# A change to a kernel

A Trainium2 kernel in raw Bass. Each change is traced through the code before it is run; then its result is given, and at the end why.

## The inputs

From the reference program:

~~~python
kernel_name = 'mk_audio_tower_d1_tok_audfeat768_r4_3a4d3a'
~~~

The reference program's inputs, by name, type and shape:

~~~text
x: float32 [8, 750, 192]
L0_tok_w_dw: float32 [192, 1, 7]
L0_tok_b_dw: float32 [192]
L0_tok_w_pw: float32 [192, 192, 1]
L0_tok_b_pw: float32 [192]
L0_tok_gamma: float32 [192]
L0_tok_beta: float32 [192]
L0_attn_w_qkv: float32 [192, 768]
L0_attn_temp: float32 [12, 1]
L0_attn_w_out: float32 [768, 192]
L0_attn_b_out: float32 [192]
L0_ffn_g1: float32 [192]
L0_ffn_b1: float32 [192]
L0_ffn_g2: float32 [192]
L0_ffn_b2: float32 [192]
L0_ffn_Wr: float32 [192]
L0_ffn_br: float32 []
L0_ffn_Wq: float32 [192, 192]
L0_ffn_bq: float32 [192]
L0_ffn_Wk: float32 [192, 192]
L0_ffn_bk: float32 [192]
L0_ffn_Wv: float32 [192, 192]
L0_ffn_bv: float32 [192]
L0_ffn_Wo: float32 [192, 192]
L0_ffn_bo: float32 [192]
L0_ffn_Wm: float32 [192, 192]
L0_ffn_bm: float32 [192]
L0_ffn_W1: float32 [192, 768]
L0_ffn_bf1: float32 [768]
L0_ffn_W2: float32 [768, 192]
L0_ffn_bf2: float32 [192]
~~~

## The kernel

This version passes the check below. Parts that the changes do not touch are left out, as marked.

~~~python
import concourse.bass as bass
from concourse import mybir
from contextlib import ExitStack
B, S, D, K = 8, 750, 192, 7
N = S // 2
P, T = 125, 3
C, CT = 96, 2
H1, IT = 12, 6
KF = N // 2 + 1
KL = D // 2 + 1
DV = D + 2
NE = N + 1
SEL = int(round(0.15 * N))
Q = 64
# ... lines 15 to 17 left out
        self.sem, self.per_batch = sem, per_batch
    def of(self, b, j=None):
        return self.sem, b * self.per_batch + (self.per_batch if j is None else j)
    def before(self, b, j=None):
        j = self.per_batch if j is None else j
        return self.sem, b * self.per_batch + (j - self.per_batch)
def audio_tower(nc, dram, out):
    fp32, bf16, fp32r = mybir.dt.float32, mybir.dt.bfloat16, mybir.dt.float32r
    ALU, ACT, AX = mybir.AluOpType, mybir.ActivationFunctionType, mybir.AxisListType
    with ExitStack() as ctx:
        def sb(name, shape, dt=fp32):
            return ctx.enter_context(nc.sbuf_tensor(name, shape, dt))
        def signal(name, per_batch=1):
            return Signal(ctx.enter_context(nc.semaphore(name)), per_batch)
# ... lines 32 to 36 left out
        ident = sb("ident_sb", [128, 128])
        rows = sb("rows_sb", [P, 8, D])
        w_qkv = sb("w_qkv_sb", [128, 4, IT * 128], fp32r)
        temp = sb("temp_sb", [128, IT])
        head_mask = sb("head_mask_sb", [128, IT, 32])
# ... lines 42 to 50 stand in the diff
        q_mask = sb("q_mask_sb", [C, 2])
        parity = sb("parity_sb", [C, 2])
        pair = sb("pair_sb", [128, 32])
        fold = sb("fold_sb", [128, Q])
        later = sb("later_sb", [P, P])
        slot = sb("slot_sb", [Q, 1])
        w_1 = sb("w_1_sb", [128, 4, IT * 128], fp32r)
# ... lines 58 to 63 stand in the diff
        res_q = sb("res_q", [P, T, D])
        zed = sb("zed", [P, T, D])
        n2T = sb("n2T", [128, 3, NE], fp32r)
# ... lines 67 to 78 left out
        ln1, ln2, ln3, ln5 = (norm_buffers(n) for n in (1, 2, 3, 5))
# ... lines 80 to 87 left out
        pi_high = sb("pi_high", [128, NE], fp32r)
        pi_parts = sb("pi_parts", [128, NE], fp32r)
        u = w_sq
        junk = sb("junk", [128, 2, NE])
        dots = sb("dots", [128, IT])
        natt = sb("natt", [128, IT])
# ... lines 94 to 106 stand in the diff
        nsT = sb("nsT", [C + 1, CT, Q + 1])
        msel = sb("msel", [Q, D])
        qb = sb("qb", [C, CT, 2, Q])
        nmax = sb("nmax", [128, IT])
# ... lines 111 to 128 stand in the diff
        w_1_32 = w_qkv32
        res_f = sb("res_f", [P, T, D])
        y_out = res_f
        xb = ctx.enter_context(nc.psum_tensor("xb", [128, 2, 512], fp32))
        yb = ctx.enter_context(nc.psum_tensor("yb", [128, 2, 512], fp32))
        zb = ctx.enter_context(nc.psum_tensor("zb", [128, 4, 512], fp32))
# ... lines 135 to 140 left out
        head_in = signal("head_in", 16)
        rest_in = signal("rest_in", 16)
        w_1_in = signal("w_1_in", 16)
        consts = signal("consts")
        pads, highs, lows = signal("pads"), signal("highs"), signal("lows")
        dw_first, dw_done = signal("dw_first", CT), signal("dw_done", CT * (K - 1))
        dw_part, dw_begun = signal("dw_part", CT * (K - 1) * (T - 1)), signal("dw_begun", CT * (T - 1))
        pw_ready, relu_done, pool_done = signal("pw_ready", T), signal("relu_done", T), signal("pool_done", T)
# ... lines 149 to 160 left out
        o_ready = signal("o_ready", 2)
# ... lines 162 to 170 stand in the diff
        sb_ready, less_done, eq_done = signal("sb_ready"), signal("less_done", T), signal("eq_done", T)
# ... lines 172 to 174 left out
        ns_ready, ns_done = signal("ns_ready"), signal("ns_done")
        q_ready, qb_done = signal("q_ready"), signal("qb_done")
        ms_ready, ms_done = signal("ms_ready"), signal("ms_done")
# ... lines 178 to 190 left out
        def tok(t):
            return slice(P * t, P * (t + 1))
        def chan(c):
            return slice(C * c, C * (c + 1))
        def pieces(dst, name, cols=slice(None)):
            dst = dst if isinstance(dst, bass.AP) else dst[:]
            n = dst.shape[0]
            cut = n - n % 16
            src = dram[name]
            return [(dst[r0:r1, cols], src[r0:r1, cols]) for r0, r1 in ((0, cut), (cut, n)) if r1 > r0]
        firsts = pieces(w_pw, "w_pw") + pieces(dw[C:C + 1, 0, :], "ones_row")
        dfts = pieces(dft_n, "dft_n") + pieces(dft_d, "dft_d")
        norms = pieces(ident, "ident") + pieces(rows, "rows", slice(0, 2))
        qkvs = pieces(w_qkv32, "w_qkv")
# ... lines 205 to 222 stand in the diff
            step(2, 1, 0, 3)
            with eng.Fori(3, B - 1) as i:
                step(i, i - 1, i - 2, i + 1)
# ... lines 226 to 233 stand in the diff
            if early(b):
# ... lines 235 to 242 left out
        def first(b):
            return isinstance(b, int) and b == 0
# ... lines 245 to 249 left out
        def _(sp):
# ... lines 251 to 254 left out
            for dst, src in firsts:
                sp.dma_start(dst, src).then_inc(first_in.sem, 16)
            for dst, src in dfts:
                sp.dma_start(dst, src).then_inc(dft_in.sem, 16)
            for dst, src in norms:
                sp.dma_start(dst, src).then_inc(norm_in.sem, 16)
            for dst, src in qkvs:
                sp.dma_start(dst, src).then_inc(qkv_in.sem, 16)
            for dst, src in heads:
                sp.dma_start(dst, src).then_inc(head_in.sem, 16)
# ... lines 265 to 268 left out
            for dst, src in rests:
                sp.dma_start(dst, src).then_inc(rest_in.sem, 16)
            sp.wait_ge(lows.sem, 1)
            sp.dma_start(w_qkv32, dram["w_1"]).then_inc(w_1_in.sem, 16)
# ... lines 273 to 290 left out
            for k, (t0, t1) in enumerate(((0, 2), (2, 3))):
                sp.wait_ge(*y_done.of(B - 1, k + 1))
                sp.dma_start(out[B - 1].rearrange("(t p) d -> p t d", p=P)[:, t0:t1], y_out[:, t0:t1, :]).then_inc(stored.sem, 16)
            sp.wait_ge(stored.sem, 16 * B + 16)
        @block.vector
# ... lines 296 to 303 stand in the diff
                    ins = dve.bn_stats(buffers[0][:, t, :], src[:, t, :])
# ... lines 305 to 312 left out
            def plus_eps(buffers, ve):
                dve.tensor_scalar(buffers[2][:], buffers[1][:, :, 1], EPS, None, ALU.add).then_inc(ve.sem, 1)
            def depthwise(b, k0, k1):
                if b is None:
                    return
                for k in range(k0, k1):
                    for c in range(CT):
# ... lines 320 to 323 left out
                        dve.scalar_tensor_tensor(out=dw[0:C, c, :], in0=x_in[:, c, k:k + S], scalar=w_dw[:, c, k:k + 1],
                                                 in1=dw[0:C, c, :], op0=ALU.mult, op1=ALU.add).then_inc(dw_done.sem, 1)
# ... lines 326 to 341 left out
            def split_low(k):
                weight, high, low = split_parts(k)
                dve.wait_ge(highs.sem, 1 if k == 0 else WEIGHTS)
                dve.tensor_tensor(low, weight, high, ALU.subtract).then_inc(lows.sem, 1)
            def pool_pairs(b):
                if not first(b):
                    dve.wait_ge(*fa_ready.before(b))
                for t in range(T):
                    dve.wait_ge(*relu_done.of(b, t + 1))
                    src = frames(b, t)
# ... lines 352 to 389 left out
            def stacked_low(c, parts, source):
                if c == 0:
                    return dve.tensor_tensor(parts[:, 2, 0:N], source[:, 0:N], parts[:, 0, 0:N], ALU.subtract)
                return dve.tensor_tensor(parts[0:64, 1, 0:N], source[64:128, 0:N], parts[64:128, 1, 0:N], ALU.subtract)
# ... lines 394 to 426 left out
            def token_products(b, j0, j1):
                for j in range(j0, j1):
                    dve.wait_ge(*pib_ready.of(b, j + 1))
                    dve.tensor_tensor(u[:, j, :], w_s[:, j, :], xb[:, j % 2, 0:NE], ALU.mult).then_inc(u_done.sem, 1)
# ... lines 431 to 434 left out
            def dots_of(b, j):
                dve.wait_ge(*u_done.of(b, j + 1))
                dve.tensor_tensor_reduce(out=junk[:, j % 2, 0:N], in0=u[:, j, 0:N], in1=w_s[:, j, 0:N], scale=1.0, scalar=0.0,
                                         op0=ALU.mult, op1=ALU.add, accum_out=dots[:, j:j + 1]).then_inc(dots_done.sem, 1)
            def attention_factors(b, h):
                part = slice(3 * h, 3 * h + 3)
                dve.wait_ge(*dots_done.of(b, 3 * h + 3))
                dve.tensor_tensor(natt[:, part], dots[:, part], u[:, part, N], ALU.mult).then_inc(att_steps.sem, 1)
                dve.wait_ge(*att_steps.of(b, 3 * h + 1))
                dve.tensor_scalar(natt[:, part], natt[:, part], -1.0, -1.0, ALU.mult, ALU.add).then_inc(att_steps.sem, 1)
                dve.wait_ge(*att_steps.of(b, 3 * h + 2))
                dve.reciprocal(natt[:, part], natt[:, part]).then_inc(att_steps.sem, 1)
            def scaled_weights(b):
                if first(b):
                    dve.wait_ge(rest_in.sem, REST)
# ... lines 450 to 452 left out
            def third_norm(b):
                dve.wait_ge(*hb_done.of(b))
                for k, (t0, t1) in enumerate(((0, 2), (2, 3))):
                    dve.wait_ge(*o_ready.of(b, k + 1))
                    dve.tensor_tensor(res[:, t0:t1, :], xb[0:P, k, 0:D * (t1 - t0)].rearrange("p (t d) -> p t d", d=D),
                                      res[:, t0:t1, :], ALU.add).then_inc(h1_done.sem, 1)
                dve.wait_ge(*h1_done.of(b))
                stats(res, ln3, bn3)
                aggregate(b, ln3, bn3, ag3)
                var = ln3[1][:, :, 1]
                dve.tensor_scalar(ve34[:, 0, :], var, EPS, None, ALU.add)
                dve.tensor_scalar(ve34[:, 1, :], var, 1 + EPS, EPS * EPS, ALU.mult, ALU.add).then_inc(ve3.sem, 1)
# ... lines 465 to 477 stand in the diff
                    dve.wait_ge(*h2_done.before(b))
                for t in range(T):
# ... lines 480 to 492 stand in the diff
                for k, (t0, t1) in enumerate(((2, 3), (0, 2))):
                    dve.wait_ge(*v_done.of(b, k + 1))
                    src = zb[0:P, 0:2, DV:DV + D] if k else joined(2)[:, DV:DV + D].unsqueeze(1)
                    dve.tensor_tensor(zed[:, t0:t1, :], src, zed[:, t0:t1, :], ALU.add).then_inc(zm_done.sem, 1)
            def ranks(b):
                dve.wait_ge(*sb_ready.of(b))
# ... lines 499 to 513 stand in the diff
                if not first(b):
                    dve.wait_ge(*mix_ready.before(b))
                dve.tensor_scalar(putT[0:Q, 0:N], xb[0:Q, 1, 0:N], slot[:], None, ALU.is_equal).then_inc(putT_done.sem, 1)
            def unselected_scores(b):
                dve.wait_ge(*sc_copied.of(b))
                dve.scalar_tensor_tensor(out=putT[Q:Q + 1, 0:N], in0=xb[Q:Q + 1, 1, 0:N], scalar=SEL - 0.5, in1=score_row[Q:Q + 1, 0:N],
                                         op0=ALU.is_gt, op1=ALU.mult).then_inc(sc_row_done.sem, 1)
            def pooled_row(b):
                dve.wait_ge(*ms_done.of(b))
                dve.tensor_scalar(pl[Q:Q + 1, 0:1], zb[Q:Q + 1, 3, 256 + D:256 + D + 1], 1e-6, None, ALU.add).then_inc(pl_steps.sem, 1)
                dve.wait_ge(*pl_steps.of(b, 1))
                dve.reciprocal(pl[Q:Q + 1, 1:2], pl[Q:Q + 1, 0:1]).then_inc(pl_steps.sem, 1)
# ... lines 526 to 528 left out
                dve.tensor_scalar(att[Q:Q + 1, :], zb[Q:Q + 1, 3, 256:256 + D], pl[Q:Q + 1, 1:2], None, ALU.mult).then_inc(pl_steps.sem, 1)
# ... lines 530 to 537 left out
            def attention_max(b, j):
# ... lines 539 to 541 left out
                dve.tensor_reduce(nmax[:, j:j + 1], score_bank(j)[:, 0:N], AX.X, ALU.max, negate=True).then_inc(qmax_done.sem, 1)
            def attention_sum(b):
                dve.wait_ge(*prob_done.of(b))
                dve.reciprocal(rsum_p[:], psum_p[:]).then_inc(rsum_done.sem, 1)
# ... lines 546 to 548 left out
                dve.tensor_tensor(spreader[:], rsum_p[:].unsqueeze(2).to_broadcast([128, IT, 32]),
                                  pair[:].unsqueeze(1).to_broadcast([128, IT, 32]), ALU.mult).then_inc(spreader_done.sem, 1)
# ... lines 551 to 594 left out
            def result(b, i):
                if i == 0:
                    dve.wait_ge(*h12_done.of(b))
                t0, t1 = ((0, 2), (2, 3))[i]
                dve.wait_ge(*w2_ready.of(b, i + 1))
                src = (xb if drained(b) else yb)[0:P, i, 0:D * (t1 - t0)].rearrange("p (t d) -> p t d", d=D) if not ends(b) else zb[0:P, t0:t1, 0:D]
                dve.tensor_tensor(y_out[:, t0:t1, :], src,
                                  res_f[:, t0:t1, :], ALU.add).then_inc(y_done.sem, 1)
            def step(p, q, r, w):
# ... lines 604 to 630 left out
                if front:
                    front_input(p)
# ... lines 633 to 639 stand in the diff
                    if j == 2:
                        depthwise(w, *taps[1])
# ... lines 642 to 644 left out
                if front:
                    token_norms(p)
                    if first(p):
                        dve.tensor_copy(head_sel[:], head_sel32).then_inc(consts.sem, 1)
# ... lines 649 to 689 left out
        def _(pool):
# ... lines 691 to 702 stand in the diff
                pool.tensor_tensor(out_[:], in_[:], half3[:] if len(in_.shape) == 3 else half3[:, 0, :], ALU.pow).then_inc(rs.sem, 1)
            def residual(b):
# ... lines 705 to 708 left out
                pool.tensor_tensor(res_f[:], res_q[:], h2[:], ALU.add).then_inc(h12_done.sem, 1)
            def residual_row(b):
# ... lines 711 to 713 left out
                pool.tensor_tensor(res_q[:], res[:], rows[:, 7:8, :].to_broadcast([P, T, D]), ALU.add).then_inc(hz_done.sem, 1)
            def step(p, q, r, w):
                if q is not None:
                    pool.wait_ge(*sc_steps.of(q))
# ... lines 718 to 727 left out
                if p is not None:
# ... lines 729 to 731 left out
                    pool.tensor_tensor(res[:], res[:], rows[:, 2:3, :].to_broadcast([P, T, D]), ALU.add).then_inc(hb_done.sem, 1)
# ... lines 733 to 738 left out
        def _(act):
            def relu(b):
                if not first(b):
                    act.wait_ge(*xhT_ready.before(b))
                for t in range(T):
                    act.wait_ge(*pw_ready.of(b, t + 1))
                    src = frames(b, t)
# ... lines 746 to 763 left out
            def split_high(k):
                weight, high, _ = split_parts(k)
                act.activation(high, weight, ACT.Copy).then_inc(highs.sem, 1)
            def spectrum_parts(b):
# ... lines 768 to 773 left out
                act.activation(fs[:, :, KF:N], xb[0:C, :, 2 * KF - 1:KF:-1], ACT.Copy, scale=-1.0).then_inc(fcs_done.sem, 1)
            def spectrum_sines(b):
                act.wait_ge(*y_ready.of(b, 1))
                act.activation(sines, xb[0:P, 1, 0:T * KL].rearrange("p (t l) -> p t l", l=KL), ACT.Copy).then_inc(sines_done.sem, 1)
            def front_input(b):
                act.wait_ge(*xhT_ready.of(b))
                if first(b):
                    act.wait_ge(pads.sem, PADS)
                else:
                    act.wait_ge(*qkv_ready.before(b))
                for c in range(CT):
                    act.activation(xhT[64 * c:128, c, 0:N], xh_bank(c)[64 * c:128, 0:N], ACT.Copy).then_inc(xhT_high.sem, 1)
                if first(b):
                    act.wait_ge(consts.sem, FILLS)
            def squares(b, j):
# ... lines 789 to 793 left out
                act.activation(w_sq[:, j, 0:N], xb[:, j % 2, 0:N], ACT.Square, accum_out=nrm[:, j:j + 1]).then_inc(sq_done.sem, 1)
            def token_exp(b):
                act.wait_ge(*lmax_done.of(b))
                act.activation(lg[:, 0:N], xb[:, 0, 0:N], ACT.Exp, bias=lgm[:, 0:1], accum_out=lgm[:, 1:2]).then_inc(lexp_done.sem, 1)
            def scaled_weights(b):
                if first(b):
                    act.wait_ge(rest_in.sem, REST)
                act.wait_ge(*att_steps.of(b, 3))
                for j in range(3):
                    ins = act.activation(w_oa[:, j, :], w_out[:, j, :], ACT.Copy, scale=natt[:, j:j + 1])
                ins.then_inc(woa_act_done.sem, 1)
            def routed_input(b):
                act.wait_ge(*nT_ready.of(b))
                if not first(b):
                    act.wait_ge(*mix_ready.before(b))
# ... lines 809 to 820 stand in the diff
                for k, (t0, t1) in enumerate(((2, 3), (0, 2))):
                    src = zb[0:P, 0:2, 0:D] if k else joined(2)[:, 0:D].unsqueeze(1)
                    act.activation(v[:, t0:t1, :], src, ACT.Copy).then_inc(v_done.sem, 1)
            def keys(b, c):
                act.wait_ge(*k_ready.of(b, c + 1))
                act.activation(kT[:, c, 0:N], zb[0:C, 2, 0:N], ACT.Identity, bias=b_k[:, c:c + 1]).then_inc(kT_done.sem, 1)
            def copy_scores(b):
# ... lines 828 to 830 left out
                act.activation(score_row[Q:Q + 1, 0:N], zb[Q:Q + 1, 3, 0:N], ACT.Copy).then_inc(sc_copied.sem, 1)
            def slots(b):
                act.wait_ge(*put_ready.of(b))
# ... lines 834 to 841 stand in the diff
                    act.wait_ge(*att_done.before(b))
                act.activation(msel[:], zb[0:Q, 3, 256:256 + D], ACT.Copy).then_inc(ms_done.sem, 1)
            def exponentials(b, j):
                act.wait_ge(*qmax_done.of(b, j + 1))
                if j == 0 and first(b):
                    act.wait_ge(pads.sem, PADS)
                    act.wait_ge(lows.sem, WEIGHTS)
# ... lines 849 to 853 left out
            def turned(b, j):
                act.wait_ge(*prT_ready.of(b, j + 1))
                act.activation(probsT[:, j, :, :], zb[0:P, 2 + j % 2, 0:T * 128].rearrange("p (t q) -> p t q", q=128),
                               ACT.Copy).then_inc(prT_done.sem, 1)
            def context(b):
# ... lines 859 to 862 left out
                act.activation(cx0[:], even_rows, ACT.Copy, scale=parity[:, 0:1]).then_inc(cx0_done.sem, 1)
            def forward_input(b):
                act.wait_ge(*n2T_ready.of(b))
                if first(b):
                    act.wait_ge(pads.sem, PADS)
                else:
                    act.wait_ge(*w1_ready.before(b))
                for c in range(CT):
                    act.activation(n2T[64 * c:128, c, 0:N], zb[64 * c:128, c, 0:N], ACT.Copy).then_inc(n2T_high.sem, 1)
            def gelus(b, j):
# ... lines 873 to 875 left out
                act.activation(gelu[:, j, 0:N], yb[:, j % 2, 0:N], ACT.Gelu, bias=b_1[:, j:j + 1]).then_inc(gelu_done.sem, 1)
# ... lines 877 to 954 left out
            pipeline(act, step)
# ... lines 956 to 976 stand in the diff
                mm(o, w[:, 2, cols], x[:, 0, :], start=False, stop=False)
                if lows[0] is not None:
                    pe.wait_ge(*lows[0])
                mm(o, w[:, 0, cols], x[:, 2, :], start=False, stop=False)
# ... lines 981 to 1016 left out
            def over_channels(b, q):
                pe.wait_ge(*fcs_done.of(b))
                if q is not None:
                    pe.wait_ge(*v_done.of(q, 1))
                    pe.wait_ge(*zm_done.of(q, 1))
                for r, f in ((1, fs), (0, fc)):
                    for t in range(T):
                        for c in range(CT):
                            ins = mm(xb[0:P, r, KL * t:KL * t + KL], f[:, c, tok(t)], dft_d[:, r, c, :], start=(c == 0), stop=(c == 1))
                    ins.then_inc(y_ready.sem, 1)
# ... lines 1027 to 1032 stand in the diff
                stacked_transposes(xh, xh_bank).then_inc(xhT_ready.sem, 1)
            def qkv(b, j):
                if j == 0:
                    if first(b):
                        pe.wait_ge(pads.sem, PADS)
# ... lines 1038 to 1050 left out
            def spread(b, j):
                if j == 0:
                    if first(b):
                        pe.wait_ge(consts.sem, SELECTORS)
# ... lines 1055 to 1057 left out
                mm(xb[:, j % 2, 0:NE], head_sel[:, j, :], pi_parts[:], start=True, stop=True).then_inc(pib_ready.sem, 1)
            def token_out(b):
                pe.wait_ge(*woa_act_done.of(b))
                for t in range(T):
                    o = xb[0:P, t // 2, D * (t % 2):D * (t % 2) + D]
                    for j in range(IT):
                        if t == 0 and j == 3:
                            pe.wait_ge(*woa_done.of(b))
                        ins = mm(o, u[:, j, tok(t)], w_oa[:, j, :], start=(j == 0), stop=(j == IT - 1))
                    if t:
                        ins.then_inc(o_ready.sem, 1)
            def routed_input(b):
# ... lines 1070 to 1076 stand in the diff
                    pe.wait_ge(lows.sem, WEIGHTS)
                pe.wait_ge(*nT_done.of(b))
# ... lines 1079 to 1081 left out
                    pe.wait_ge(*h2_done.before(b))
                for t in range(T):
# ... lines 1084 to 1103 stand in the diff
                    pe.wait_ge(*sines_done.of(p))
                else:
                    pe.wait_ge(*v_done.of(b, 1))
                    pe.wait_ge(*zm_done.of(b, 1))
# ... lines 1108 to 1111 left out
            def slots(b):
                pe.wait_ge(*v_done.of(b))
                pe.wait_ge(*zm_done.of(b))
                pe.wait_ge(*putT_done.of(b))
                for t in range(T):
                    ins = mm(zb[0:P, 0, Q * t:Q * t + Q], putT[0:Q, tok(t)], ident[0:Q, 0:Q], start=True, stop=True)
                ins.then_inc(put_ready.sem, 1)
            def selected(b):
                pe.wait_ge(*sc_copied.of(b))
# ... lines 1121 to 1140 stand in the diff
                else:
# ... lines 1142 to 1171 left out
            def context(b):
                pe.wait_ge(*spreader_done.of(b))
                for c in range(CT):
                    ins = mm(zb[0:C, 1, 4 * Q + Q * c:5 * Q + Q * c], spreader[:, 3 * c:3 * c + 3, :].rearrange("p j d -> p (j d)"),
                             fold[:], start=True, stop=True)
                ins.then_inc(rsT_ready.sem, 1)
# ... lines 1178 to 1184 stand in the diff
                if t == 0:
                    pe.wait_ge(*att_done.of(b))
                ins = mm(zb[0:P, 2 + t // 2, D * (t % 2):D * (t % 2) + D], putT[:, tok(t)], att[:], start=True, stop=True)
                if t:
                    ins.then_inc(mix_ready.sem, 1)
            def forward_input(b):
                pe.wait_ge(*n2_done.of(b))
                stacked_transposes(n2, lambda c: zb[:, c]).then_inc(n2T_ready.sem, 1)
            def forward_up(b, j):
                if j == 0:
                    pe.wait_ge(*n2T_done.of(b))
                    if first(b):
                        pe.wait_ge(lows.sem, WEIGHTS)
# ... lines 1198 to 1204 left out
            def forward_down(b, t, j, q=None):
                if t == 0:
                    if j == 0 and q is not None:
                        pe.wait_ge(*prob_done.of(q, 3))
                    if j == 0 and first(b):
                        pe.wait_ge(rest_in.sem, REST)
# ... lines 1211 to 1225 left out
            def step(p, q, r, w):
# ... lines 1227 to 1294 left out
                if last and front:
# ... lines 1296 to 1301 stand in the diff
                    idle_products(yb[:, 0], 2)
# ... lines 1303 to 1373 left out
def kernel(**inputs):
    import numpy as np
    import concourse.bacc as bacc
    from concourse.bass_utils import run_bass_kernel_spmd as run
    f = np.float32
    a = {k: np.asarray(v) for k, v in inputs.items()}
    def tiles(w, p):
# ... lines 1381 to 1388 stand in the diff
    n, k, d = np.arange(N), np.arange(KF), np.arange(D)
    turn_n = 2 * np.pi * ((n[:, None] * k) % N) / N
    turn_d = 2 * np.pi * ((d[:, None] * np.arange(KL)) % D) / D
    p128, q = np.arange(128), np.arange(Q)
    head = 2 * np.arange(IT)[None, :] + (p128 // 64)[:, None]
    r32, j6 = np.arange(32), np.arange(IT)
# ... lines 1395 to 1398 left out
    data = {
# ... lines 1400 to 1405 left out
        "rows": np.broadcast_to(np.stack([a["L0_tok_gamma"], a["L0_tok_beta"], a["L0_attn_b_out"], a["L0_ffn_g1"], a["L0_ffn_b1"],
                                          a["L0_ffn_g2"], a["L0_ffn_b2"], a["L0_ffn_bf2"]]), (P, 8, D)),
        "ident": np.eye(128, dtype=f),
        "w_qkv": stacked(a["L0_attn_w_qkv"]),
        "temp": a["L0_attn_temp"][:, 0][head],
        "head_mask": mask,
# ... lines 1412 to 1425 stand in the diff
        "fold": (p128[:, None] % 64 == q).astype(f),
        "later": np.triu(np.ones((P, P), f), 1),
        "slot": np.where(q < SEL, q, -1).astype(f)[:, None],
        "w_1": stacked(a["L0_ffn_W1"]),
        "b_1": a["L0_ffn_bf1"].reshape(IT, 128).T,
        "w_2": tiles(a["L0_ffn_W2"], 128),
# ... lines 1432 to 1435 left out
    for name, value in data.items():
# ... lines 1437 to 1439 left out
        dram[name] = nc.dram_tensor(f"in_{name}", value.shape, mybir.dt.float32, kind="ExternalInput").ap()
# ... lines 1441 to 1444 left out
~~~

## The check

Each version is built for the chip and then run in the instruction-level simulator with its race detector on. The run must end, and the outputs must be finite and agree with the reference within bounds. A version can fail by a data race, a semaphore race, a deadlock, NaN or inf, wrong values, a read of memory that it has not written, or a refusal by the build. The simulator fills memory that was never written with NaN and refuses most reads of bytes that still belong to an earlier tile. The race detector takes semaphore waits and drains, with what follows from them, as order. Queue order serves between TensorE's matmuls and transposes, except in the row-tile case below; on another engine it does not order a compute instruction's write after an earlier compute instruction's read, whatever the distance. It also counts as data races, when nothing orders them, two engines on one PSUM bank and 32-partition quadrant, reads included; two matmuls from different row tiles of one tiling mode into one bank and quadrant; and two Pool instructions in which different Q7 cores both read or both write the same 16 partitions, the cores being counted from each operand's start partition. A wait on an engine's compute instruction covers its earlier compute instructions. Most reads of SBUF or PSUM bytes last written under another tensor's name are refused, padding included.

## Change 1, to the kernel above

~~~diff
--- before.py
+++ after.py
@@ -42,9 +42,9 @@
         low_rows = sb("low_rows_sb", [128, 1])
         head_sel = sb("head_sel_sb", [128, IT, 128], fp32r)
         w_out = sb("w_out_sb", [128, IT, D])
-        w_k = sb("w_k_sb", [C, 2, CT, D], fp32r)
+        w_k = sb("w_k_sb", [128, 4, D], fp32r)
         b_k = sb("b_k_sb", [C, CT])
-        w_vm = sb("w_vm_sb", [C + 1, 2, CT, DV + D], fp32r)
+        w_vm = sb("w_vm_sb", [128, 4, DV + D], fp32r)
         w_q = sb("w_q_sb", [C + 1, CT, D])
         w_o = sb("w_o_sb", [C + 1, CT, D])
         w_m = sb("w_m_sb", [C + 1, CT, D + 1])
@@ -58,6 +58,8 @@
         b_1 = sb("b_1_sb", [128, IT])
         w_2 = sb("w_2_sb", [128, IT, D])
         half3 = sb("half3", [P, 2, T])
+        b_v = sb("b_v_sb", [C, CT, C + 1])
+        b_r = sb("b_r_sb", [P, 1])
         ones = sb("ones", [P, C])
         ones_bf = sb("ones_bf", [P, Q + 1], bf16)
         res = sb("res", [P, T, D])
@@ -94,13 +96,13 @@
         w_oa = scratch[:].rearrange("p a n -> p (a n)")[:, 0:IT * D].rearrange("p (j d) -> p j d", d=D)
         ve34 = sb("ve34", [P, 2, T])
         rs34 = sb("rs34", [P, 2, T])
-        nr = sb("nr", [P, T, CT, C + 1])
-        nT = sb("nT", [C + 1, 2, CT, NE], fp32r)
+        nr = sb("nr", [P, T, D + 2])
+        nT = sb("nT", [128, 3, NE], fp32r)
         kT = sb("kT", [C, CT, NE])
         v = sb("v", [P, T, D])
         sexp = sb("sexp", [P, T])
         less = sb("less", [P, T, NE], bf16)
-        putT = sb("putT", [Q + 1, NE])
+        putT = sb("putT", [C + 1, NE])
         score_row = sb("score_row", [Q + 1, NE])
         put = sb("put", [P, T, Q + 1])
         pl = sb("pl", [Q + 1, 2])
@@ -111,18 +113,19 @@
         psum_p = sb("psum_p", [128, IT])
         rsum_p = sb("rsum_p", [128, IT])
         probs = sb("probs", [128, IT, NE])
-        head_sel32 = probs[:, :, 0:128]
-        w_k32 = kT[:].rearrange("c t n -> c (t n)")[:, 0:CT * D].rearrange("c (t d) -> c t d", d=D)
-        w_v32 = v[0:C + 1].rearrange("c t n -> c (t n)")[:, 0:CT * (D + 1)].rearrange("c (t d) -> c t d", d=D + 1)
+        staged = probs[:].rearrange("p j n -> p (j n)")
+        VM32, K32 = IT * 128, IT * 128 + 2 * (DV + D)
+        head_sel32 = staged[:, 0:VM32].rearrange("p (j n) -> p j n", n=128)
+        w_vm32 = staged[:, VM32:K32].rearrange("p (t d) -> p t d", t=2)
+        w_k32 = staged[:, K32:K32 + 2 * D].rearrange("p (t d) -> p t d", t=2)
         probsT = sb("probsT", [P, IT, T, 128])
         spreader = sb("spreader", [128, IT, 32])
         cx0 = sb("cx0", [C, CT, Q])
         cx1 = sb("cx1", [C, CT, Q])
         cxT = sb("cxT", [C + 1, CT, Q])
-        att = sb("att", [Q + 1, D])
+        att = sb("att", [C + 1, D])
         n2 = sb("n2", [P, T, D])
         h2 = sb("h2", [P, T, D])
-        w_m32 = h2[0:C + 1].rearrange("c t n -> c (t n)")[:, 0:CT * D].rearrange("c (t d) -> c t d", d=D)
         table_hint = sb("table_hint", [1, 1])
         gelu = sb("gelu", [128, IT, NE])
         w_qkv32 = gelu[:].rearrange("c j n -> c (j n)")[:, 0:2 * IT * 128].rearrange("c (t i) -> c t i", t=2)
@@ -162,9 +165,9 @@
         hb_done, h1_done = signal("hb_done"), signal("h1_done", 2)
         bn3, ag3, ve3, rs3 = signal("bn3"), signal("ag3"), signal("ve3"), signal("rs3")
         z_done, nrt_done, nr_done = signal("z_done", T), signal("nrt_done", T), signal("nr_done", T)
-        nT_ready, nT_high, nT_done = signal("nT_ready"), signal("nT_high"), signal("nT_done")
+        nT_ready, nT_high, nT_done = signal("nT_ready"), signal("nT_high", CT), signal("nT_done", CT)
         sc_copied, sc_row_done = signal("sc_copied"), signal("sc_row_done")
-        zm_done, bias_done = signal("zm_done", 2), signal("bias_done")
+        zm_done, bias_done, bv_ready = signal("zm_done", 2), signal("bias_done", 3), signal("bv_ready")
         k_ready, kT_done = signal("k_ready", CT), signal("kT_done", CT)
         v_ready, v_done, sexp_done = signal("v_ready", 2), signal("v_done", 2), signal("sexp_done", 2)
         sc_steps = signal("sc_steps", 3)
@@ -205,18 +208,15 @@
         heads = (pieces(head_mask, "head_mask") + pieces(temp, "temp") + pieces(head_sel32, "head_sel") + pieces(low_rows, "low_rows")
                  + pieces(rows, "rows", slice(2, 8)))
         rests = [x for dst, name in (
-            (w_out, "w_out"), (w_k32, "w_k"), (w_v32, "w_v"), (w_m32, "w_m"), (w_m, "w_ms"), (w_2, "w_2"), (w_q, "w_q"), (w_o, "w_o"),
+            (w_out, "w_out"), (w_k32, "w_k"), (w_vm32, "w_vm"), (att[C:C + 1, :], "b_m"), (b_v, "b_v"), (b_r, "b_r"), (w_m, "w_ms"), (w_2, "w_2"), (w_q, "w_q"), (w_o, "w_o"),
             (b_k, "b_k"), (q_mask, "q_mask"), (parity, "parity"), (pair, "pair"), (fold, "fold"), (later, "later"), (slot, "slot"), (b_1, "b_1"),
             (cxT[C:C + 1, 0, :], "ones_q2")) for x in pieces(dst, name)]
-        PADS, WEIGHTS = 6, 5
-        FILLS, SELECTORS = 5, 6
+        PADS, WEIGHTS = 3, 4
+        FILLS, SELECTORS = 8, 9
         FIRST, DFT, NORM, QKV, HEAD, REST = (16 * len(x) for x in (firsts, dfts, norms, qkvs, heads, rests))
         def split_parts(k):
-            if k < 2:
-                parts = (w_qkv, w_1)[k]
-                return w_qkv32, parts[:, 0:2, :], parts[:, 2:4, :]
-            weight, parts = ((w_k32, w_k[:]), (w_v32, w_vm[:, :, :, 0:D + 1]), (w_m32, w_vm[:, :, :, DV:DV + D]))[k - 2]
-            return weight, parts[:, 0], parts[:, 1]
+            parts = (w_qkv, w_1, w_k, w_vm)[k]
+            return (w_qkv32, w_1_32, w_k32, w_vm32)[k], parts[:, 0:2, :], parts[:, 2:4, :]
         def pipeline(eng, step):
             step(0, None, None, 1)
             step(1, 0, None, 2)
@@ -226,8 +226,6 @@
             step(B - 1, B - 2, B - 3, None)
             step(None, B - 1, B - 2, None)
             step(None, None, B - 1, None)
-        def halves(rows192):
-            return rows192.rearrange("p (c x) -> p c x", x=C)
         def joined(t):
             return zb[0:P, t] if t < 2 else xb[0:P, 1]
         def frames(b, t):
@@ -296,8 +294,11 @@
         def _(dve):
             dve.memset(ones[:], 1.0).then_inc(consts.sem, 1)
             dve.memset(ones_bf[:], 1.0).then_inc(consts.sem, 1)
-            dve.memset(nr[:, :, 0, C:C + 1], 1.0).then_inc(consts.sem, 1)
+            dve.memset(nr[:, :, D:D + 1], 1.0).then_inc(consts.sem, 1)
             dve.memset(w_s[:, :, N:NE], 1.0).then_inc(consts.sem, 1)
+            dve.memset(att[Q:C, :], 0.0).then_inc(consts.sem, 1)
+            dve.memset(putT[Q:C, :], 0.0).then_inc(consts.sem, 1)
+            dve.memset(putT[C:C + 1, :], 1.0).then_inc(consts.sem, 1)
             dve.wait_ge(taps_in.sem, 16)
             def stats(src, buffers, bn):
                 for t in range(T):
@@ -465,13 +466,13 @@
                 if not first(b):
                     dve.wait_ge(*ns_ready.before(b))
                 for t in range(T):
-                    dve.scalar_tensor_tensor(out=nr[:, t, :, 0:C], in0=halves(res[:, t, :]), scalar=ln3[1][:, t, 0:1], in1=halves(rows[:, 3, :]),
+                    dve.scalar_tensor_tensor(out=nr[:, t, 0:D], in0=res[:, t, :], scalar=ln3[1][:, t, 0:1], in1=rows[:, 3, :],
                                              op0=ALU.subtract, op1=ALU.mult).then_inc(nrt_done.sem, 1)
             def third_norm_end(b):
                 dve.wait_ge(*rs3.of(b))
                 for t in range(T):
                     dve.wait_ge(*nrt_done.of(b, t + 1))
-                    dve.scalar_tensor_tensor(out=nr[:, t, :, 0:C], in0=nr[:, t, :, 0:C], scalar=rs34[:, 1, t:t + 1], in1=halves(rows[:, 4, :]),
+                    dve.scalar_tensor_tensor(out=nr[:, t, 0:D], in0=nr[:, t, 0:D], scalar=rs34[:, 1, t:t + 1], in1=rows[:, 4, :],
                                              op0=ALU.mult, op1=ALU.add).then_inc(nr_done.sem, 1)
             def block_input(b):
                 if not first(b):
@@ -480,13 +481,14 @@
                     dve.tensor_scalar(zed[:, t, :], res[:, t, :], ln3[1][:, t, 0:1], rs34[:, 0, t:t + 1],
                                       ALU.subtract, ALU.mult).then_inc(z_done.sem, 1)
             def routed_input(b):
-                dve.wait_ge(*nT_high.of(b))
-                dve.tensor_tensor(nT[0:C, 1, :, 0:N], zb[0:C, 0:2, 0:N], nT[0:C, 0, :, 0:N], ALU.subtract).then_inc(nT_done.sem, 1)
+                for c in range(CT):
+                    dve.wait_ge(*nT_high.of(b, c + 1))
+                    stacked_low(c, nT, zb[:, c]).then_inc(nT_done.sem, 1)
             def scores(b):
                 dve.wait_ge(*sexp_done.of(b))
                 dve.tensor_scalar(sexp[:], sexp[:], 1.0, None, ALU.add).then_inc(sc_steps.sem, 1)
                 dve.wait_ge(*sc_steps.of(b, 1))
-                dve.reciprocal(nr[:, :, 1, C], sexp[:]).then_inc(sc_steps.sem, 1)
+                dve.reciprocal(nr[:, :, D + 1], sexp[:]).then_inc(sc_steps.sem, 1)
                 dve.reciprocal(put[:, :, Q], sexp[:]).then_inc(sc_steps.sem, 1)
             def block_mix(b):
                 dve.wait_ge(*z_done.of(b))
@@ -499,15 +501,15 @@
                 if not first(b):
                     dve.wait_ge(*rk_ready.before(b))
                 for t in range(T):
-                    dve.scalar_tensor_tensor(out=less[:, t, tok(t)], in0=zb[0:P, 3, tok(t)], scalar=nr[:, t, 1, C:C + 1], in1=later[:],
+                    dve.scalar_tensor_tensor(out=less[:, t, tok(t)], in0=zb[0:P, 3, tok(t)], scalar=nr[:, t, D + 1:D + 2], in1=later[:],
                                              op0=ALU.is_equal, op1=ALU.mult).then_inc(eq_done.sem, 1)
                 for t in range(T):
                     if t > 0:
-                        dve.tensor_scalar(less[:, t, 0:P * t], zb[0:P, 3, 0:P * t], nr[:, t, 1, C:C + 1], None, ALU.is_gt)
+                        dve.tensor_scalar(less[:, t, 0:P * t], zb[0:P, 3, 0:P * t], nr[:, t, D + 1:D + 2], None, ALU.is_gt)
                     if t < T - 1:
-                        dve.tensor_scalar(less[:, t, P * t + P:N], zb[0:P, 3, P * t + P:N], nr[:, t, 1, C:C + 1], None, ALU.is_ge)
+                        dve.tensor_scalar(less[:, t, P * t + P:N], zb[0:P, 3, P * t + P:N], nr[:, t, D + 1:D + 2], None, ALU.is_ge)
                     dve.wait_ge(*eq_done.of(b, t + 1))
-                    dve.scalar_tensor_tensor(out=less[:, t, tok(t)], in0=zb[0:P, 3, tok(t)], scalar=nr[:, t, 1, C:C + 1],
+                    dve.scalar_tensor_tensor(out=less[:, t, tok(t)], in0=zb[0:P, 3, tok(t)], scalar=nr[:, t, D + 1:D + 2],
                                              in1=less[:, t, tok(t)], op0=ALU.is_gt, op1=ALU.add).then_inc(less_done.sem, 1)
             def slots(b):
                 dve.wait_ge(*rk_ready.of(b))
@@ -633,7 +635,11 @@
                 if first(p):
                     for k in range(1, WEIGHTS):
                         split_low(k)
-                    dve.tensor_tensor(w_o[C:C + 1, 0, :], w_o[C:C + 1, 0, :], w_m32[C:C + 1, 0, :], ALU.subtract).then_inc(bias_done.sem, 1)
+                    dve.tensor_scalar(b_r[:], b_r[:], -1.0, None, ALU.mult).then_inc(bias_done.sem, 1)
+                    dve.tensor_tensor(w_o[C:C + 1, 0, :], w_o[C:C + 1, 0, :], att[C:C + 1, :], ALU.subtract).then_inc(bias_done.sem, 1)
+                    dve.wait_ge(*bias_done.of(0, 2))
+                    dve.wait_ge(*bv_ready.of(0))
+                    dve.tensor_tensor(w_o[C:C + 1, 0, :], zb[C:C + 1, 0, 0:D], w_o[C:C + 1, 0, :], ALU.add).then_inc(bias_done.sem, 1)
                 for j in range(IT):
                     if middle:
                         attention_max(q, j)
@@ -691,12 +697,7 @@
             pool.memset(half3[:], -0.5).then_inc(consts.sem, 1)
             for tokens in (xhT, n2T):
                 pool.memset(tokens[:, :, N:NE].bitcast(fp32), 0.0).then_inc(pads.sem, 1)
-            pool.memset(nT[:, :, :, N:NE].bitcast(fp32), 0.0).then_inc(pads.sem, 1)
-            pool.memset(w_vm[:, :, :, D + 1:DV].bitcast(fp32), 0.0).then_inc(pads.sem, 1)
-            pool.wait_ge(pads.sem, 4)
-            pool.memset(nT[C:C + 1, 0, 0, 0:N].bitcast(fp32), 1.0).then_inc(pads.sem, 1)
-            pool.wait_ge(pads.sem, 5)
-            pool.memset(nT[C:C + 1, 1, 0, 0:N].bitcast(fp32), 0.0).then_inc(pads.sem, 1)
+            pool.memset(nT[:, :, N:NE].bitcast(fp32), 0.0).then_inc(pads.sem, 1)
             pool.wait_ge(pads.sem, PADS)
             def power(b, out_, in_, ve, rs):
                 pool.wait_ge(*ve.of(b))
@@ -809,12 +810,15 @@
                 else:
                     act.wait_ge(pads.sem, PADS)
                     act.wait_ge(lows.sem, WEIGHTS)
-                act.activation(nT[0:C, 0, :, 0:N], zb[0:C, 0:2, 0:N], ACT.Copy).then_inc(nT_high.sem, 1)
+                for c in range(CT):
+                    act.activation(nT[64 * c:128, c, 0:N], zb[64 * c:128, c, 0:N], ACT.Copy).then_inc(nT_high.sem, 1)
             def joined_values(b):
                 for k, (t0, t1) in enumerate(((0, 2), (2, 3))):
                     act.wait_ge(*v_ready.of(b, k + 1))
                     src = zb[0:P, 0:2, D] if k == 0 else joined(2)[:, D:D + 1]
-                    act.activation(sexp[:, t0:t1], src, ACT.Exp, scale=-1.0).then_inc(sexp_done.sem, 1)
+                    if k == 0 and first(b):
+                        act.wait_ge(*bias_done.of(0, 1))
+                    act.activation(sexp[:, t0:t1], src, ACT.Exp, scale=-1.0, bias=b_r[:]).then_inc(sexp_done.sem, 1)
                 if not first(b):
                     act.wait_ge(*pv_ready.before(b))
                     act.wait_ge(*ql_ready.before(b))
@@ -834,8 +838,8 @@
                 act.activation(put[:, :, 0:Q], zb[0:P, 0, 0:T * Q].rearrange("p (t q) -> p t q", q=Q), ACT.Copy).then_inc(put_done.sem, 1)
             def selected(b):
                 act.wait_ge(*ns_ready.of(b))
-                act.activation(nsT[:, 0, :], zb[0:C + 1, 3, 0:Q + 1], ACT.Copy)
-                act.activation(nsT[0:C, 1, :], zb[0:C, 3, Q + 1:2 * Q + 2], ACT.Copy).then_inc(ns_done.sem, 1)
+                act.activation(nsT[0:C, 0, :], zb[0:C, 3, 0:Q + 1], ACT.Copy)
+                act.activation(nsT[:, 1, :], zb[0:C + 1, 3, Q + 1:2 * Q + 2], ACT.Copy).then_inc(ns_done.sem, 1)
             def selected_mix(b):
                 act.wait_ge(*ms_ready.of(b))
                 if not first(b):
@@ -956,21 +960,13 @@
         @block.tensor
         def _(pe):
             mm = pe.matmul
-            def transposes(src, dst):
-                for c in range(CT):
-                    for t in range(T):
-                        ins = pe.transpose(dst[0:C, c, tok(t)], src[:, t, c, 0:C], ident[0:P, 0:P])
-                return ins
             def stacked_transposes(src, bank):
                 for c in range(CT):
                     for t in range(T):
                         ins = pe.transpose(bank(c)[:, tok(t)], src[:, t, 64 * c:64 * c + 128], ident[0:P, 0:P])
                 return ins
             pe.wait_ge(first_in.sem, FIRST)
-            def split_product(o, a, b, start, stop):
-                for k, l in ((0, 0), (0, 1), (1, 0)):
-                    ins = mm(o, a[:, k], b[:, l], start=start and k + l == 0, stop=stop and k == 1)
-                return ins
+            PASSES = ((0, 0), (2, 0), (0, 2), (1, 1), (3, 1))
             def stacked_product(o, w, j, x, lows=(None, None)):
                 cols = slice(128 * j, 128 * j + 128)
                 mm(o, w[:, 0, cols], x[:, 0, :], start=True, stop=False)
@@ -1027,6 +1023,10 @@
             def front_input(b, r):
                 if first(b):
                     pe.wait_ge(norm_in.sem, NORM)
+                    pe.wait_ge(rest_in.sem, REST)
+                    for c in range(CT):
+                        ins = mm(zb[0:C + 1, 0, 0:D], b_v[:, c, :], w_o[0:C, c, :], start=(c == 0), stop=(c == 1))
+                    ins.then_inc(bv_ready.sem, 1)
                 if r is not None:
                     pe.wait_ge(*gelu_done.of(r))
                 pe.wait_ge(*xh_done.of(b))
@@ -1070,7 +1070,7 @@
                 pe.wait_ge(*nr_done.of(b))
                 if not first(b):
                     pe.wait_ge(*n2T_done.before(b))
-                transposes(nr, zb).then_inc(nT_ready.sem, 1)
+                stacked_transposes(nr, lambda c: zb[:, c]).then_inc(nT_ready.sem, 1)
             def joined_values(b, p):
                 if first(b):
                     pe.wait_ge(pads.sem, PADS)
@@ -1084,20 +1084,20 @@
                     if t == 2 and p is not None:
                         pe.wait_ge(*fcs_done.of(p))
                     o = joined(t)[:, 0:DV + D]
-                    split_product(o, nT[:, :, 0, tok(t)], w_vm[:, :, 0, :], True, False)
-                    ins = split_product(o, nT[0:C, :, 1, tok(t)], w_vm[0:C, :, 1, :], False, True)
+                    for i, (w, x) in enumerate(PASSES):
+                        ins = mm(o, nT[:, x, tok(t)], w_vm[:, w, :], start=(i == 0), stop=(i == 4))
                     if t:
                         ins.then_inc(v_ready.sem, 1)
             def keys(b, k):
                 if k:
                     pe.wait_ge(*kT_done.of(b, 1))
-                for c in range(CT):
-                    ins = split_product(zb[0:C, 2, 0:NE], w_k[:, :, c, chan(k)], nT[0:C, :, c, :], c == 0, c == 1)
+                for i, (w, x) in enumerate(PASSES):
+                    ins = mm(zb[0:C, 2, 0:NE], w_k[:, w, chan(k)], nT[:, x, :], start=(i == 0), stop=(i == 4))
                 ins.then_inc(k_ready.sem, 1)
             def score_sums(b):
                 pe.wait_ge(*sc_steps.of(b, 2))
                 for t in range(T):
-                    ins = pe.transpose(zb[0:P, 3, tok(t)], nr[:, t, 1, C:C + 1].to_broadcast([P, P]), ident[0:P, 0:P])
+                    ins = pe.transpose(zb[0:P, 3, tok(t)], nr[:, t, D + 1:D + 2].to_broadcast([P, P]), ident[0:P, 0:P])
                 ins.then_inc(sb_ready.sem, 1)
             def ranks(b, p):
                 if p is not None:
@@ -1121,20 +1121,20 @@
                 pe.wait_ge(*sc_steps.of(b))
                 pe.wait_ge(*put_done.of(b))
                 for c in range(CT):
-                    n = C + 1 - c
+                    n = C + c
                     for t in range(T):
-                        ins = mm(zb[0:n, 3, (Q + 1) * c:(Q + 1) * c + Q + 1], nr[:, t, c, 0:n], put[:, t, :], start=(t == 0), stop=(t == T - 1))
+                        ins = mm(zb[0:n, 3, (Q + 1) * c:(Q + 1) * c + Q + 1], nr[:, t, C * c:C * c + n], put[:, t, :], start=(t == 0), stop=(t == T - 1))
                 ins.then_inc(ns_ready.sem, 1)
             def selected_queries(b):
                 pe.wait_ge(*ns_done.of(b))
                 for k in range(CT):
                     o = zb[0:C, 3, Q * k:Q * k + Q]
-                    mm(o, w_q[:, 0, chan(k)], nsT[:, 0, 0:Q], start=True, stop=False)
-                    ins = mm(o, w_q[0:C, 1, chan(k)], nsT[0:C, 1, 0:Q], start=False, stop=True)
+                    mm(o, w_q[0:C, 0, chan(k)], nsT[0:C, 0, 0:Q], start=True, stop=False)
+                    ins = mm(o, w_q[:, 1, chan(k)], nsT[:, 1, 0:Q], start=False, stop=True)
                 ins.then_inc(q_ready.sem, 1)
             def selected_mix(b):
-                mm(zb[0:Q + 1, 3, 256:256 + D + 1], nsT[:, 0, :], w_m[:, 0, :], start=True, stop=False)
-                mm(zb[0:Q + 1, 3, 256:256 + D + 1], nsT[0:C, 1, :], w_m[0:C, 1, :], start=False, stop=True).then_inc(ms_ready.sem, 1)
+                mm(zb[0:Q + 1, 3, 256:256 + D + 1], nsT[0:C, 0, :], w_m[0:C, 0, :], start=True, stop=False)
+                mm(zb[0:Q + 1, 3, 256:256 + D + 1], nsT[:, 1, :], w_m[:, 1, :], start=False, stop=True).then_inc(ms_ready.sem, 1)
             def logits(b, c, r):
                 if c == 0:
                     pe.wait_ge(*qb_done.of(b))
@@ -1178,7 +1178,7 @@
             def attention_out(b):
                 pe.wait_ge(*cxT_done.of(b))
                 if first(b):
-                    pe.wait_ge(bias_done.sem, 1)
+                    pe.wait_ge(*bias_done.of(0))
                 mm(zb[0:Q, 1, 0:D], cxT[:, 0, :], w_o[:, 0, :], start=True, stop=False)
                 mm(zb[0:Q, 1, 0:D], cxT[0:C, 1, :], w_o[0:C, 1, :], start=False, stop=True).then_inc(ao_ready.sem, 1)
             def replaced(b, t):
@@ -1296,6 +1296,7 @@
                     for j in range(IT):
                         forward_down(r, 0, j, q)
                 if alone:
+                    pe.wait_ge(*bias_done.of(0))
                     idle_products(zb[:, 0], 2)
                 if second:
                     pe.wait_ge(*prob_done.of(q, 3))
@@ -1381,8 +1382,8 @@
         return np.ascontiguousarray(w.reshape(-1, p, w.shape[-1]).transpose(1, 0, 2))
     def stacked(w):
         return np.stack([w[0:128], np.concatenate([w[128:], w[128:]])], 1)
-    def with_row(w, row):
-        extra = np.stack([row, np.zeros_like(row)])[None]
+    def with_row(w, row, c=0):
+        extra = np.stack([row, np.zeros_like(row)][::-1 if c else 1])[None]
         return np.concatenate([tiles(w, C), extra], 0)
     x = np.zeros((B, CT, C, S + 6), f)
     x[:, :, :, 3:3 + S] = a["x"].transpose(0, 2, 1).reshape(B, CT, C, S)
@@ -1412,14 +1413,15 @@
         "head_sel": sel.reshape(128, IT, 128),
         "low_rows": -(p128[:, None] % 8 // 4 == 1).astype(f),
         "w_out": tiles(a["L0_attn_w_out"], 128),
-        "w_k": tiles(a["L0_ffn_Wk"], C),
+        "w_k": stacked(a["L0_ffn_Wk"]),
         "b_k": a["L0_ffn_bk"].reshape(CT, C).T,
-        "w_v": with_row(np.concatenate([a["L0_ffn_Wv"], a["L0_ffn_Wr"][:, None]], 1),
-                        np.concatenate([a["L0_ffn_bv"], a["L0_ffn_br"].reshape(1)])),
-        "w_q": with_row(a["L0_ffn_Wq"], a["L0_ffn_bq"]),
+        "w_vm": stacked(np.concatenate([a["L0_ffn_Wv"], a["L0_ffn_Wr"][:, None], np.zeros((D, 1), f), a["L0_ffn_Wm"]], 1)),
+        "b_v": np.concatenate([np.zeros((C, CT, C), f), a["L0_ffn_bv"].reshape(CT, C).T[:, :, None]], 2),
+        "b_r": np.broadcast_to(a["L0_ffn_br"].reshape(1, 1), (P, 1)),
+        "b_m": a["L0_ffn_bm"][None],
+        "w_q": with_row(a["L0_ffn_Wq"], a["L0_ffn_bq"], 1),
         "w_o": with_row(a["L0_ffn_Wo"], a["L0_ffn_bo"]),
-        "w_m": with_row(a["L0_ffn_Wm"], a["L0_ffn_bm"]),
-        "w_ms": with_row(np.concatenate([a["L0_ffn_Wm"], np.zeros((D, 1), f)], 1), np.eye(1, D + 1, D, dtype=f)[0]),
+        "w_ms": with_row(np.concatenate([a["L0_ffn_Wm"], np.zeros((D, 1), f)], 1), np.eye(1, D + 1, D, dtype=f)[0], 1),
         "q_mask": 0.25 * (np.arange(C)[:, None] // 16 % 2 == np.arange(2)).astype(f),
         "parity": (np.arange(C)[:, None] // 16 % 2 == np.arange(2)).astype(f),
         "pair": (p128[:, None] // 64 == np.arange(32) // 16).astype(f),
~~~

### Trace

1. Hunks in order.
- `w_k` becomes [128,4,D] and `w_vm` [128,4,DV+D]. `b_v` and `b_r` are new.
- `nr` becomes [P,T,D+2], `nT` [128,3,NE], and `putT` and `att` get 97 rows.
- Staging moves from `kT`, `v` and `h2` into `probs`.
- `nT_high`/`nT_done` count CT, `bias_done` counts 3, and `bv_ready` is new.
- `rests`, `PADS`, `WEIGHTS`, `FILLS`, `SELECTORS` and `split_parts` are rewritten.
- DVE: three more memsets, third-norm indices, stacked lows, score column D+1, bias arithmetic.
- Pool: one `nT` memset. ACT: stacked highs, biased Exp, `nsT` order.
- PE: `PASSES`, a bias product in `zb` bank 0, stacked transposes, ones row moved to c=1, one wait before idle products.
- Host arrays are reshaped to match.

2. Staging sizes. `probs` holds 6*376 = 2256 words. `VM32` = 768, `K32` = 768+2*386 = 1540, and the end is 1540+384 = 1924, which fits. `w_vm` host columns are 192+1+1+192 = 386, equal to DV+D. SBUF growth: `b_v` 776 B and `b_r` 4 B, against `nT` going from 6016 to 4512 B. `w_k`, `w_vm` and `nr` keep their bytes, so the total falls.

3. Can `probs` be overwritten while still staged? ACT's `exponentials` has `act.wait_ge(lows.sem, WEIGHTS)` for the first batch. All four lows come after all highs, since `split_low` waits highs at `WEIGHTS`. DVE's copy of `head_sel32` is issued in step 0, and `qmax_done` for batch 0 comes from DVE in a later step, so that wait covers it. The three regions are disjoint for the loads.

4. Counts.
- `consts`: DVE gives ones, ones_bf, nr, w_s, att, putT, putT = 7, and Pool's `half3` makes 8 = `FILLS`. The head_sel copy makes 9 = `SELECTORS`. Could that copy stand in for Pool's memset? It follows `token_norms(p)` in DVE order, and front work needs Pool's `power`, which reads `half3`.
- `pads`: xhT, n2T, nT = 3 = `PADS`.
- `WEIGHTS` = 4 matches the four-entry tuples. ACT's calls of `split_high` are left out.

5. `rests` pieces. `att[C:C+1, :]` has n = 1, so cut = 0 and one piece remains, against `b_m` of (1,192). `b_r` has 125 rows in pieces of 112 and 13. `b_v` is [96,2,97] on both sides. The DVE memset `att[Q:C, :]` covers rows 64 to 95 and the DMA covers row 96, so they do not meet. Memset starts at 64 and 96 are quadrant starts.

6. Values in `nT`. ACT writes [0:128,0] and [64:128,1]. `stacked_low` writes [:,2] for c=0 and [0:64,1] for c=1. Pool fills column 375 of all three. Plane 1 is thus lows of channels 128-191 over their highs, against weights with those rows twice. `PASSES` gives high*high, low*high and high*low for channels 0-127, and (1,1), (3,1) for the rest. Nothing is read unwritten.

7. Order on `zb` during routed input. For c=0, ACT reads bank 0, then DVE waits `nT_high.of(b, 1)`. While DVE reads bank 0, ACT is on bank 1. For c=1 DVE waits 2. PE's joined products into bank 0 wait `nT_done.of(b)`, now 2 per batch. Overwriting `nT` for batch 1 waits `mix_ready.before(b)` on ACT, and DVE inherits it through `nT_high`.

8. Operand shapes. Values: stationary [128,125], moving [128,386], output 386 of 512 columns. Keys: stationary [128,96], moving [128,376], even. For fp32r, the `w_vm` columns include the zero column 193, so no padding memset is needed.

9. Ones row. `selected` takes n = 96 for c=0 and 97 for c=1, so `nr[:, t, 96:193]` ends at column D, which is memset to 1. Its output occupies columns 65 to 129. ACT copies `zb[0:C + 1, 3, Q + 1:2 * Q + 2]` into `nsT[:, 1, :]`. `with_row(..., 1)` reverses the extra row, placing bq and the unit row at c=1. Row 96 of `nsT` plane 0 stays unwritten; printed readers use only 0:C there.

10. Router bias. DVE negates `b_r` and increments `bias_done` to 1. ACT waits `bias_done.of(0, 1)` before `scale=-1.0, bias=b_r[:]`, giving exp(-x-br). The first DVE read of `b_r` and `att[C]` comes after `split_low(3)`. Its highs need `w_vm32`, a `rests` load; ACT's own wait is not printed.

11. Value bias. Output row 96 of `mm(zb[0:C + 1, 0, 0:D], b_v[:, c, :], w_o[0:C, c, :])` is bv·Wo, because only column 96 of `b_v` is nonzero. Normalized attention weights sum to one, so adding it to bo is right. The DVE sequence counts 2, waits 2 and `bv_ready`, then adds from PSUM, with one PSUM input only. `attention_out` waits 3. PE reads rows 0-95 of `w_o` while DVE changes row 96, so there is no overlap.

12. Mix bias. `replaced` now contracts 97 rows: 0-63 selected, 64 pooled, 65-95 zero by zero, 96 ones by bm. bm reaches every token once, and `w_o`'s row has bm subtracted for selected ones, as the old product did for `zed`. PE has waited `REST` in front_input, so `att[C]` has landed.

13. Is `zb` bank 0 free for the bias product? It is issued before `pe.wait_ge(*xh_done.of(b))`. Batch 0's pooling and relu reads precede its spectrum, and `over_channels` already waited `fcs_done`; the PE step order is left out. Before DVE's read, the printed rewriter is `idle_products(zb[:, 0], 2)`, now behind `pe.wait_ge(*bias_done.of(0))`. `xh_bank` is left out, but for any part of it in `yb` the guard is `gelu_done.of(r)`, the reader of `yb`.

14. Could those new waits deadlock? `rest_in` depends on SP, whose lines 265 to 268 are left out. DVE's bias work precedes its j loop and needs only highs and `bv_ready`, which PE gives before the idle products. PE's `spread` already required `SELECTORS`, after the same splits, so no printed cycle appears.

15. Removed helpers `transposes`, `split_product` and `halves` have no remaining printed caller. No step found a fault. The riskiest new access is DVE's read of `zb[C:C + 1, 0, 0:D]`, closed by the `bv_ready` wait and by PE's `bias_done.of(0)` wait. The forecast is a pass, with residual risk in hidden bank use and step order.

Verdict before the run: it passes the check (chance of passing: 77 in 100).

### Result

The version passed the check.

## Why change 1 passed

A near version failed with a data race:

~~~text
RaceCondition: Serialization hazard (Pool instruction with Q7 core 4 writing SBUF partitions 64-79 then Pool instruction with Q7 core 0 writing SBUF partitions 64-79): the earlier instruction is Pool instruction #8 and engine Pool is only synchronized with Pool instructions through #4 when the current instruction issues; two Q7 cores both reading, or both writing, the same 16 SBUF partitions at the same time can corrupt data and hang the Pool engine (seen on trn2 hardware). Make the Pool engine wait for the earlier instruction's completion before it issues the current one.
Earlier instruction:
[cut]
~~~

From that version to this one:

~~~diff
--- before.py
+++ after.py
@@ -146,5 +146,4 @@
         w_1_in = signal("w_1_in", 16)
         consts = signal("consts")
-        rows_zero = signal("rows_zero")
         pads, highs, lows = signal("pads"), signal("highs"), signal("lows")
         dw_first, dw_done = signal("dw_first", CT), signal("dw_done", CT * (K - 1))
@@ -213,6 +212,6 @@
             (b_k, "b_k"), (q_mask, "q_mask"), (parity, "parity"), (pair, "pair"), (fold, "fold"), (later, "later"), (slot, "slot"), (b_1, "b_1"),
             (cxT[C:C + 1, 0, :], "ones_q2")) for x in pieces(dst, name)]
-        PADS, WEIGHTS = 4, 4
-        FILLS, SELECTORS = 5, 6
+        PADS, WEIGHTS = 3, 4
+        FILLS, SELECTORS = 8, 9
         FIRST, DFT, NORM, QKV, HEAD, REST = (16 * len(x) for x in (firsts, dfts, norms, qkvs, heads, rests))
         def split_parts(k):
@@ -298,4 +297,7 @@
             dve.memset(nr[:, :, D:D + 1], 1.0).then_inc(consts.sem, 1)
             dve.memset(w_s[:, :, N:NE], 1.0).then_inc(consts.sem, 1)
+            dve.memset(att[Q:C, :], 0.0).then_inc(consts.sem, 1)
+            dve.memset(putT[Q:C, :], 0.0).then_inc(consts.sem, 1)
+            dve.memset(putT[C:C + 1, :], 1.0).then_inc(consts.sem, 1)
             dve.wait_ge(taps_in.sem, 16)
             def stats(src, buffers, bn):
@@ -697,9 +699,5 @@
                 pool.memset(tokens[:, :, N:NE].bitcast(fp32), 0.0).then_inc(pads.sem, 1)
             pool.memset(nT[:, :, N:NE].bitcast(fp32), 0.0).then_inc(pads.sem, 1)
-            pool.memset(att[Q:C, :], 0.0).then_inc(rows_zero.sem, 1)
-            pool.memset(putT[Q:C, :], 0.0).then_inc(rows_zero.sem, 1)
-            pool.memset(putT[C:C + 1, :], 1.0).then_inc(rows_zero.sem, 1)
-            pool.wait_ge(rows_zero.sem, 3)
-            pool.memset(half3[:, 0, 0:1], -0.5).then_inc(pads.sem, 1)
+            pool.wait_ge(pads.sem, PADS)
             def power(b, out_, in_, ve, rs):
                 pool.wait_ge(*ve.of(b))
~~~

The easiest place to break was the filling of rows 64 to 95 of `att` and `putT`, needed now that `replaced` contracts 97 rows.

The near version did it on Pool: `pool.memset(att[Q:C, :], 0.0)` straight after `pool.memset(nT[:, :, N:NE].bitcast(fp32), 0.0)`. By the settled rule, Q7 cores are counted from the operand's start partition. The `nT` memset starts at 0, so core 4 writes partitions 64-79. The `att` memset starts at 64, so core 0 writes them. That matches the message's cores 4 and 0. The pair is thus a memset that starts at 0, probably `nT`, and a fill that starts at 64, probably that of `att`. The near version's printed Pool lines put no wait between the two, and the message finds Pool synchronized only through #4.

The passing version moves the three fills to DVE, as in `dve.memset(att[Q:C, :], 0.0).then_inc(consts.sem, 1)`. The printed Pool memsets left, `half3`, `xhT`, `n2T` and `nT`, are whole tensors or all-row slices, so they start at partition 0 and a given core keeps the same partitions. `pool.wait_ge(pads.sem, PADS)` then orders them before later Pool work. The counts follow: `consts` reaches 7 from DVE plus 1 from Pool, 8 = `FILLS`; `pads` reaches 3 = `PADS`.

The trace in hindsight. The forecast was right. One sentence of step 3 is false, though its conclusion holds: not all four lows come after all highs, because `dve.wait_ge(highs.sem, 1 if k == 0 else WEIGHTS)` lets the first low run after one high, and the load of `w_1`, which `split_high(1)` reads, itself waits `lows` at 1. The other three lows do wait `WEIGHTS`, so `lows` at `WEIGHTS` still implies that all highs are done. The trace never tested the Q7 risk. Step 1 lists "Pool: one `nT` memset" and step 5 checks quadrant starts of the DVE fills, but no step asks which core would write partitions 64-79, so its reasons do not cover this place.

Its riskiest access, the DVE read of `zb[C:C + 1, 0, 0:D]`, is closed by `bv_ready` and `bias_done.of(0)` as steps 11 and 13 say.

Steps 4, 10, 13 and 14 rest in part on left-out lines: calls of `split_high`, ACT's load wait, PE step order with `xh_bank`, and SP's loads. The result settles those doubts for the simulator; a chip is not run.

To carry over. When a change adds Pool fills at a nonzero start partition, count the Q7 cores from that start and compare them with neighbouring Pool instructions on the same 16 partitions. Look for a wait between them, or for the fill on another engine with the semaphore totals adjusted.
